# A change to a kernel

A Trainium2 kernel in raw Bass. Each change is traced through the code before it is run; then its result is given, and at the end why.

## The inputs

From the reference program:

~~~python
kernel_name = 'mk_vit_tower_d1_tok_img1024_r4_126472'
~~~

The reference program's inputs, by name, type and shape:

~~~text
x: float32 [16, 4, 128, 256]
L0_tok_w1: float32 [32, 128]
L0_tok_b1: float32 [32]
L0_tok_w2: float32 [512, 32]
L0_tok_b2: float32 [512]
L0_attn_Wq: float32 [256, 256]
L0_attn_Wk: float32 [256, 256]
L0_attn_Wv: float32 [256, 256]
L0_attn_Wo: float32 [256, 256]
L0_attn_rel_emb: float32 [32, 16]
L0_ffn_Wg: float32 [256, 8]
L0_ffn_bg: float32 [8]
L0_ffn_W1: float32 [8, 256, 1024]
L0_ffn_b1: float32 [8, 1024]
L0_ffn_W2: float32 [8, 1024, 256]
L0_ffn_b2: float32 [8, 256]
~~~

## The kernel

This version passes the check below. Parts that the changes do not touch are left out, as marked.

~~~python
from contextlib import ExitStack
import numpy as np
import concourse.bass as bass
from concourse import mybir
F32 = mybir.dt.float32
I32 = mybir.dt.int32
ALU = mybir.AluOpType
ACT = mybir.ActivationFunctionType
AX = mybir.AxisListType
P = 128
B, G, S, D = 16, 4, 128, 256
DC = D // P
HEADS, HD = 16, 16
HPC = P // HD
CH = 4
NCH = HEADS // CH
TOKH = 32
E, H, TOPK = 8, 1024, 2
HC = H // P
BUCKETS, MAX_DIST = 32, 128
LN_EPS = 1e-5
GATE_EPS = 1e-12
NG = 4
N_TOK = B * S
SLOTS = N_TOK * TOPK
TILES = SLOTS // P + E - 1
REGION = N_TOK + P
LROWS = (E * REGION + P) // P
FOLD = 16
META = 4
HIGHEST = 3.0e38
def relative_buckets():
    r = np.arange(-(S - 1), S)
    half, exact = BUCKETS // 2, BUCKETS // 4
    far = np.maximum(np.abs(r), 1).astype(np.float32) / np.float32(exact)
    far = np.log(far) / np.float32(np.log(MAX_DIST / exact)) * np.float32(half - exact)
    far = np.minimum(exact + far.astype(np.int32), half - 1)
    bucket = np.where(r > 0, half, 0) + np.where(np.abs(r) < exact, np.abs(r), far)
    return (np.arange(BUCKETS)[:, None] == bucket[None, :]).astype(np.float32)
def vit_layer_kernel(nc, x, tok_w1, tok_b1, tok_w2, tok_b2, Wq, Wk, Wv, Wo, rel_emb,
                     Wg, bg, W1, b1, W2, b2, out):
    rel_hot = nc.inline_tensor(relative_buckets(), "rel_hot").ap()
    NREL = 2 * S - 1
    rel_dram = nc.dram_tensor("rel_dram", [HEADS, NREL + 1], F32)
    xn_dram = nc.dram_tensor("xn_dram", [N_TOK, D], F32)
    meta_dram = nc.dram_tensor("meta_dram", [E * REGION + P, META], F32)
    y_dram = nc.dram_tensor("y_dram", [SLOTS + P, D], F32)
    with ExitStack() as ctx:
        def sb(name, shape, dt=F32):
            return ctx.enter_context(nc.sbuf_tensor(name, shape, dt))
        def ps(name):
            return ctx.enter_context(nc.psum_tensor(name, [P, 512], F32))
        def sem(name):
            return ctx.enter_context(nc.semaphore(name))
        w1s = sb("w1s", [P, E * DC * H])
        xw2 = sb("xw2", [P, B * G * D])
        x_v = xw2[:, :].rearrange("p (b g d) -> p b g d", b=B, g=G)
        h_all = sb("h_all", [P, B * D])
        relb = sb("relb", [P, HEADS * S])
        kbd = sb("kbd", [P, DC * HPC * S])
        v_s = sb("v_s", [P, D])
        ctx_n = sb("ctx_n", [P, D])
        prob = [sb(f"prob{i}", [P, HEADS * S]) for i in range(2)]
        pT = [sb(f"pT{i}", [P, CH * S]) for i in range(2)]
        wT = [sb(f"wT{i}", [P, DC * D]) for i in range(4)]
# ... lines 66 to 72 left out
        before = sb("before", [P, P])
# ... lines 74 to 93 left out
        seen = sb("seen", [P, E])
        pos = sb("pos", [P, NG * TOPK], I32)
        meta = sb("meta", [P, NG * TOPK * META])
        e_minus = sb("e_minus", [P, E])
        e_base = sb("e_base", [P, E])
        tokid = sb("tokid", [P, B])
        b1T = sb("b1T", [P, E * HC])
        c_n = sb("c_n", [1, E])
# ... lines 102 to 115 left out
        rel_mirror = kbd
        mirror = xn1[:, 0:P]
        sel = w1s[:, (E - 1) * DC * H:E * DC * H]
        w2T_tok = sel[0:TOKH, 0:G * P]
        w1T_tok = sel[:, 512:512 + TOKH]
        tl, te = sel[:, 576:576 + G * B], sel[:, 640:640 + G * B]
        xsum, tmx, tsm, trc = (sel[:, 704 + i * B:704 + (i + 1) * B] for i in range(4))
        tokh = sel[0:TOKH, 768:768 + B]
        padrecs = sel[:, 800:800 + LROWS * META]
        fold = w1s[:, (E - 2) * DC * H:(E - 1) * DC * H]
        folded = sel[:, 1540:1540 + B * FOLD]
        pad_slot = sel[:, 1400:1400 + LROWS].bitcast(I32)
        hpre = prob[0][:, 0:H]
        hT = prob[0][:, H:2 * H]
        xs = prob[1][:, 0:D]
        xsT = prob[1][:, D:2 * D]
        ysum = prob[1][:, 2 * D:3 * D]
        yout = prob[1][:, 3 * D:4 * D]
        ypair = w1s[:, 0:B * TOPK * D]
        metas = kbd[:, 0:TILES * META]
        c_ge, c_gt, c_w = (kbd[0:1, 256 + i * TILES * E:][:, 0:n] for i, n in enumerate(
            (TILES * E, TILES * E, E * E)))
        c_e, c_pass, c_in, c_ok, c_row = (kbd[0:1, 1280 + i * TILES:1280 + (i + 1) * TILES] for i in range(5))
        tile_no = kbd[0:1, 1536:1536 + TILES]
        incl = kbd[0:1, 1600:1600 + E * E]
        psS = [ps("psS0"), ps("psS1")]
        psP = [ps("psP0"), ps("psP1")]
        psQK = ps("psQK")
        psVO = ps("psVO")
        psCX = ps("psCX")
        psG = ps("psG")
        LGC, RKC = DC * S, DC * S + E
        x_in = [sem(f"x_in{i}") for i in range(B // NG)]
        small_in, relemb_in = sem("small_in"), sem("relemb_in")
        relrow_out = sem("relrow_out")
        rel_in = sem("rel_in")
        w1_in = sem("w1_in")
# ... lines 153 to 158 left out
        dv_const = sem("dv_const")
        setup_ps = sem("setup_ps")
        setup_sb = sem("setup_sb")
        rel_ps = sem("rel_ps")
        rel_sb = sem("rel_sb")
        xsum_ok, xpart, xpart_ok = sem("xsum_ok"), sem("xpart"), sem("xpart_ok")
        tokh_ps, tokh_sb = sem("tokh_ps"), sem("tokh_sb")
        tl_ps, tl_step, te_sb = sem("tl_ps"), sem("tl_step"), sem("te_sb")
        tok_first = sem("tok_first")
        tok_acc = sem("tok_acc")
        ln1, ln1_pow = sem("ln1"), sem("ln1_pow")
        cxT_ps, cxT_sb = sem("cxT_ps"), sem("cxT_sb")
        qk_ps, v_ps = sem("qk_ps"), sem("v_ps")
        qk_sb, v_sb = sem("qk_sb"), sem("v_sb")
        k_sb = [sem("k_sb0"), sem("k_sb1")]
        s_ps, s_min, s_exp, s_rcp = (sem(n) for n in ("s_ps", "s_min", "s_exp", "s_rcp"))
        pT_ps, pT_sb, pv_ps = sem("pT_ps"), sem("pT_sb"), sem("pv_ps")
        ctx_ok, o_ps, h2_sb = sem("ctx_ok"), sem("o_ps"), sem("h2_sb")
        ln2, ln2_pow, xn2_out = sem("ln2"), sem("ln2_pow"), sem("xn2_out")
        x2T_ps, x2T_sb, lg_ps, lg_sb = sem("x2T_ps"), sem("x2T_sb"), sem("lg_ps"), sem("lg_sb")
        gate_step, gate_exp, gate_exp_in = sem("gate_step"), sem("gate_exp"), sem("gate_exp_in")
        recs_out = sem("recs_out")
        rank_ps, pos_ok, scat = sem("rank_ps"), sem("pos_ok"), sem("scat")
        cnt_ps, cnt_step, tables_ok = sem("cnt_ps"), sem("cnt_step"), sem("tables_ok")
        pad_ok, pad_out, metas_in = sem("pad_ok"), sem("pad_out"), sem("metas_in")
        tok_now_ok, x_gath = sem("tok_now_ok"), sem("x_gath")
        xsT_ps, xsT_sb = sem("xsT_ps"), sem("xsT_sb")
        hid_ps, hid_sb = sem("hid_ps"), sem("hid_sb")
        hT_ps, hT_sb = sem("hT_ps"), sem("hT_sb")
        y_ps, y_step, y_sb, y_scat = sem("y_ps"), sem("y_step"), sem("y_sb"), sem("y_scat")
        pair_in = [sem(f"pair_in{i}") for i in range(B // NG)]
        add_step, fin_ok, fin_out = sem("add_step"), sem("fin_ok"), sem("fin_out")
        LN1_N = 4
        LN2_N = 4
        GATE_N = 28
        PICKS_AT = 25
        def hcol(b, n=1):
            return h_all[:, bass.ds(b * D, n * D)]
        def chunks(t, n, w):
            return t.rearrange("p (n w) -> p n w", n=n, w=w)
        def over(t, n):
            return t.unsqueeze(2).to_broadcast([t.shape[0], t.shape[1], n])
        def under(t, n):
            return t.unsqueeze(1).to_broadcast([t.shape[0], n, t.shape[1]])
        def later(b, n=0):
            return not isinstance(b, int) or b > n
        def mask_keys(eng, b, c):
            eng.wait_ge(qk_sb, b + 1)
            if later(b):
                eng.wait_ge(s_ps, NCH * b)
            eng.tensor_tensor(
                chunks(kbd[:, c * HPC * S:(c + 1) * HPC * S], HPC, S),
                under(qkT[:, (DC + c) * S:(DC + c + 1) * S], HPC), over(hmask[:, :], S), ALU.mult) \
                .then_inc(k_sb[c], 1)
        def own_wait(eng):
            eng.sem_inc(waited[eng.engine], 1)
        def part(t, a, b):
            return t.rearrange("p (g b) -> p g b", g=G)[:, :, a:b]
        block = ctx.enter_context(nc.Block())
        @block.sync
        def _(sp):
            for t, w in enumerate((Wq, Wk, Wv, Wo)):
                sp.dma_start(chunks(w_raw[t], DC, D), w.rearrange("(c p) i -> p c i", p=P)) \
                    .then_inc(small_in, 16)
            for b in range(B):
                if b == NG:
                    sp.wait_ge(relrow_out, 16)
                sp.dma_start(x_v[:, b], x[b].rearrange("g c d -> c g d")).then_inc(x_in[b // NG], 16)
            w1_v = w1s[:, :].rearrange("p (e c h) -> p e c h", e=E, c=DC)
            for e in range(E):
                if e == E - 2:
                    sp.wait_ge(xpart_ok, B // NG - 1)
                if e == E - 1:
                    sp.wait_ge(tl_step, 12)
                    sp.wait_ge(pad_out, 16)
                sp.dma_start(w1_v[:, e], W1[e].rearrange("(c p) h -> p c h", p=P)).then_inc(w1_in, 16)
            w2_e = xw2[:, :].rearrange("p (e c d) -> p e c d", e=E, c=HC)
            def store_xn2(b):
                sp.wait_ge(ln2, LN2_N * (b + 1))
                sp.dma_start(xn_dram.ap()[bass.ds(b * S, S), :], xn2[:, :]).then_inc(xn2_out, 16)
            with sp.Fori(0, E) as e:
                sp.wait_ge(tok_acc, (G - 1) * (2 * e + 2))
                sp.dma_start(w2_e[:, bass.ds(e, 1)], W2[bass.ds(e, 1)].rearrange(
                    "e (c p) d -> p e c d", p=P)).then_inc(w2_in, 16)
                for u in range(2):
                    store_xn2(2 * e + u)
            sp.wait_ge(s_min, NCH * B)
            sp.dma_start(relb[:, 0:E * D], b2.rearrange("e d -> (e d)").partition_broadcast(P)) \
                .then_inc(b2_in, 16)
            sp.wait_ge(tables_ok, 1)
            sp.wait_ge(scat, 16 * TOPK * B)
            def load_records(j):
                row = sp.value_load(tile_row[0:1, bass.ds(j, 1)], min_val=0, max_val=E * REGION)
                sp.dma_start(metas[:, bass.ds(j * META, META)],
                             meta_dram.ap()[bass.ds(row, P), :]).then_inc(metas_in, 16)
            load_records(0)
            with sp.Fori(1, TILES) as j:
                sp.wait_ge(metas_in, 16 * j)
                load_records(j)
            sp.wait_ge(y_scat, 16 * TILES)
            sp.wait_ge(hid_ps, TILES)
            y_pairs = y_dram.ap()[0:SLOTS, :].rearrange("(b p k) d -> p b (k d)", p=P, k=TOPK)
            y_v = ypair.rearrange("p (b n) -> p b n", b=B)
            for i in range(B // NG):
                sp.dma_start(y_v[:, NG * i:NG * i + NG], y_pairs[:, NG * i:NG * i + NG]) \
                    .then_inc(pair_in[i], 16)
            out_v = out.rearrange("b p d -> p b d")
            h_v = h_all[:, :].rearrange("p (b d) -> p b d", b=B)
            for i in range(B // NG):
                sp.wait_ge(fin_ok, i + 1)
                sp.dma_start(out_v[:, NG * i:NG * i + NG], h_v[:, NG * i:NG * i + NG]) \
                    .then_inc(fin_out, 16)
            sp.wait_ge(fin_out, 16 * (B // NG))
        @block.gpsimd
        def _(pool):
            pool.sem_inc(recs_out, 1)
            pool.memset(ident[:, :], 0.0).then_inc(gp_const, 1)
            pool.memset(mirror, 0.0).then_inc(gp_const, 1)
            pool.memset(before[:, :], 1.0).then_inc(gp_const, 1)
            pool.memset(hmask[:, :], -float(HD) ** -0.5).then_inc(gp_const, 1)
            pool.memset(padrecs[:, :], 0.0).then_inc(gp_const, 1)
            pool.wait_ge(gp_const, 5)
            pool.affine_select(out=ident[:, :], in_=ident[:, :], compare_op=ALU.not_equal, fill=1.0,
                               base=0, pattern=[[-1, P]], channel_multiplier=1).then_inc(gp_const, 1)
            pool.affine_select(out=mirror, in_=mirror, compare_op=ALU.not_equal, fill=1.0,
                               base=-(P - 1), pattern=[[1, P]], channel_multiplier=1).then_inc(gp_const, 1)
            pool.affine_select(out=before[:, :], in_=before[:, :], compare_op=ALU.is_gt, fill=0.0,
                               base=0, pattern=[[1, P]], channel_multiplier=-1).then_inc(gp_const, 1)
            pool.affine_select(out=hmask[:, :], in_=hmask[:, :], compare_op=ALU.is_ge, fill=0.0,
                               base=0, pattern=[[-HD, HPC]], channel_multiplier=1).then_inc(gp_const, 1)
            pool.iota(pad_slot, pattern=[[1, LROWS]], base=0, channel_multiplier=LROWS) \
                .then_inc(gp_const, 1)
            pool.iota(e_minus[:, :], pattern=[[1, E]], base=-E, channel_multiplier=0,
                      allow_small_or_imprecise_dtypes=True).then_inc(gp_const, 1)
            pool.iota(e_base[:, :], pattern=[[REGION, E]], base=0, channel_multiplier=0,
                      allow_small_or_imprecise_dtypes=True).then_inc(gp_const, 1)
            pool.iota(tokid[:, :], pattern=[[S, B]], base=0, channel_multiplier=1,
                      allow_small_or_imprecise_dtypes=True).then_inc(gp_const, 1)
            pool.wait_ge(gp_const, 9)
# ... lines 298 to 300 left out
            pool.wait_ge(pad_ok, 2)
            pool.dma_start(meta_dram.ap().rearrange("(p n) w -> p (n w)", p=P), padrecs) \
                .then_inc(pad_out, 16)
            def rstd_of(i, ln, n, done):
                pool.wait_ge(ln, n)
                pool.wait_ge(dv_const, 1)
                pool.tensor_tensor(rstd[i][:, :], ve[i][:, :], minus_half[:, :], ALU.pow) \
                    .then_inc(done, 1)
            def scatter_records(g, a, b):
                pool.wait_ge(pos_ok, g + 2)
                pool.wait_ge(pad_out, 16)
                own_wait(pool)
                for i in range(a, b):
                    pool.indirect_dma_start(
                        out=meta_dram.ap()[:, :],
                        out_offset=bass.IndirectOffsetOnAxis(ap=pos[:, i:i + 1], axis=0),
                        in_=meta[:, i * META:(i + 1) * META], in_offset=None).then_inc(scat, 16)
            def records_out(g):
                pool.wait_ge(scat, 16 * NG * TOPK * (g + 1))
                pool.sem_inc(recs_out, 1)
            def step(i, front=True, late=True, nxt=True, batch=None, half=0):
                if nxt:
                    rstd_of(0, ln1, LN1_N * (i + 1) + 3, ln1_pow)
                if front:
                    mask_keys(pool, i, 1)
                if late:
                    rstd_of(1, ln2, LN2_N * (i - 2) + 3, ln2_pow)
                if batch is not None:
                    scatter_records(batch, half * NG, (half + 1) * NG)
                    if half == TOPK - 1:
                        records_out(batch)
            def group(g, last=False):
                step(g * NG + 6)
                step(g * NG + 7, nxt=not last)
                step(g * NG + 8, front=not last, nxt=not last, batch=g, half=0)
                step(g * NG + 9, front=not last, nxt=not last, batch=g, half=1)
            fold_steps = [0]
            def fold_images(n):
                pool.wait_ge(x_in[n], 16 * NG)
                if n > 1:
                    pool.wait_ge(xpart_ok, n - 1)
                src, w = chunks(xw2[:, n * NG * G * D:(n + 1) * NG * G * D], NG, G * D), G * D // 2
                part_sums = chunks(fold, NG, w)
                while w >= FOLD:
                    dst = part_sums[:, :, 0:w] if w > FOLD else chunks(folded, B, FOLD)[:, n * NG:(n + 1) * NG]
                    i = pool.tensor_tensor(dst, src[:, :, 0:w], src[:, :, w:2 * w], ALU.add)
                    if w > FOLD:
                        i.then_inc(xpart, 1)
# ... lines 349 to 364 left out
            pool.iota(tile_no, pattern=[[1, TILES]], base=0, channel_multiplier=0,
                      allow_small_or_imprecise_dtypes=True).then_inc(gp_late, 1)
            pool.memset(incl, 1.0).then_inc(gp_late, 1)
            pool.wait_ge(gp_late, 2)
            pool.affine_select(out=incl, in_=incl, compare_op=ALU.is_ge, fill=0.0, base=0,
                               pattern=[[1, E], [-1, E]], channel_multiplier=0).then_inc(gp_late, 1)
            scatter_records(B // NG - 1, 0, NG * TOPK)
            def gather(j):
                pool.wait_ge(tok_now_ok, j + 1)
                own_wait(pool)
                pool.indirect_dma_start(
                    out=xs, out_offset=None, in_=xn_dram.ap()[:, :],
                    in_offset=bass.IndirectOffsetOnAxis(ap=tok_now[:, 0:1], axis=0)) \
                    .then_inc(x_gath, 16)
            def scatter(j):
                pool.wait_ge(y_sb, j + 2)
                own_wait(pool)
                pool.indirect_dma_start(
                    out=y_dram.ap()[:, :],
                    out_offset=bass.IndirectOffsetOnAxis(ap=dst_now[:, 0:1], axis=0),
                    in_=yout, in_offset=None).then_inc(y_scat, 16)
            pool.wait_ge(xn2_out, 16 * B)
            gather(0)
            pool.wait_ge(xsT_ps, 1)
            gather(1)
            pool.wait_ge(xsT_ps, 2)
            gather(2)
            with pool.Fori(1, TILES - 2) as j:
                pool.wait_ge(xsT_ps, j + 2)
                gather(j + 2)
                scatter(j - 1)
            scatter(TILES - 3)
            scatter(TILES - 2)
            scatter(TILES - 1)
        @block.scalar
        def _(act):
            act.dma_start(rel_hot_s, rel_hot).then_inc(relemb_in, 16)
            act.dma_start(rel_emb_s, rel_emb).then_inc(relemb_in, 16)
            act.dma_start(tok_w1_raw, tok_w1).then_inc(small_in, 16)
            act.dma_start(chunks(tok_w2_raw, G, TOKH), tok_w2.rearrange("(c g) h -> c g h", g=G)) \
                .then_inc(small_in, 16)
            act.dma_start(tb1[:, :], tok_b1.unsqueeze(1)).then_inc(small_in, 16)
            act.dma_start(tb2[:, :], tok_b2.rearrange("(c g) -> c g", g=G)).then_inc(small_in, 16)
            act.dma_start(b1_raw, b1.rearrange("e (c p) -> (e c) p", p=P)).then_inc(small_in, 16)
            act.dma_start(chunks(wg_s[:, :], DC, E), Wg.rearrange("(c p) e -> p c e", p=P)) \
                .then_inc(small_in, 16)
            act.dma_start(bg_s[:, :], bg.partition_broadcast(P)).then_inc(small_in, 16)
            act.wait_ge(rel_ps, 1)
            act.copy(rel_rows, psG[0:HEADS, 0:NREL]).then_inc(rel_sb, 1)
            act.wait_ge(rel_sb, 1)
            act.dma_start(rel_dram.ap()[:, 0:NREL], rel_rows).then_inc(relrow_out, 16)
            act.wait_ge(relrow_out, 16)
            act.dma_start(chunks(rel_mirror[:, :], HEADS, S),
                          bass.AP(rel_dram, 0, [(1, P), (NREL + 1, HEADS), (1, S)])) \
                .then_inc(rel_in, 16)
            def select_hidden(n, a, b):
                act.wait_ge(tokh_ps, n + 1)
                act.activation(tokh[:, a:b], psG[0:TOKH, 256 + a:256 + b], ACT.Gelu_apprx_tanh,
                               bias=tb1[:, 0:1], scale=1.0 / D).then_inc(tokh_sb, 1)
            def select_exps(n, a, b):
                act.wait_ge(tl_step, 6 * n + 3)
                act.activation(part(te, a, b), part(tl, a, b), ACT.Exp).then_inc(te_sb, 1)
            def first_group(b):
                act.wait_ge(tl_step, 6 if isinstance(b, int) and b < NG else 12)
                act.activation(hcol(b), xw2[:, bass.ds(b * (G * D), D)], ACT.Copy,
                               scale=tsel[:, bass.ds(b, 1)]).then_inc(tok_first, 1)
            def cxT_evac(b):
                act.wait_ge(cxT_ps, b + 1)
                if later(b):
                    act.wait_ge(v_ps, min(b, B) if isinstance(b, int) else b)
                if isinstance(b, int) and b > B:
                    act.wait_ge(o_ps, b - 2)
                lo = 0 if later(b, 1) else DC * S
                hi = DC * S if isinstance(b, int) and b >= B else 2 * DC * S
                act.copy(cxT[:, lo:hi], psCX[:, lo:hi]).then_inc(cxT_sb, 1)
            def qk_evac(b):
                act.wait_ge(qk_ps, b + 1)
                if later(b):
                    act.wait_ge(s_ps, NCH * b)
                act.copy(qkT[:, :], psQK[:, :]).then_inc(qk_sb, 1)
            def pT_evac(b, c):
                act.wait_ge(pT_ps, NCH * b + c + 1)
                if isinstance(b, int) and b == 0 and c < 2:
                    pass
                else:
                    act.wait_ge(pv_ps, NCH * b + c - 1)
                act.copy(pT[c % 2][:, :], psP[c % 2][:, :]).then_inc(pT_sb, 1)
# ... lines 452 to 463 left out
            def v_evac(b):
                act.wait_ge(v_ps, b + 1)
                if later(b):
                    act.wait_ge(pv_ps, NCH * b)
                if later(b, 1):
                    act.wait_ge(h2_sb, b - 1)
                act.copy(v_s[:, :], psVO[:, 0:D]).then_inc(v_sb, 1)
            def x2T_evac(b):
                act.wait_ge(x2T_ps, b + 1)
                if not (isinstance(b, int) and b == 0):
                    act.wait_ge(lg_ps, b)
                act.copy(x2T[:, :], psG[:, 0:DC * S]).then_inc(x2T_sb, 1)
            def step(i, u, front=True, back=True, late=True, nxt=True, batch=None):
                if nxt:
                    first_group(i + 1)
# ... lines 479 to 501 left out
            def gate_exps(g):
                act.wait_ge(gate_exp_in, g + 1)
                act.activation(gt["e"][:, :], gt["d"][:, :], ACT.Exp).then_inc(gate_exp, 1)
# ... lines 505 to 515 left out
            def group(g, last=False):
                step(g * NG + 6, 0, batch=g)
                step(g * NG + 7, 1, nxt=not last)
                step(g * NG + 8, 0, front=not last, nxt=not last)
                step(g * NG + 9, 1, front=not last, back=not last, nxt=not last)
# ... lines 521 to 527 left out
            def hidden_activation(j):
                e = act.value_load(tile_e[0:1, bass.ds(j, 1)], min_val=0, max_val=E - 1)
                act.wait_ge(y_ps, j + 1)
                for c in range(HC):
                    if c % 4 == 0:
                        act.wait_ge(hT_ps, 2 * j + c // 4 + 1)
                    i = act.activation(hT[:, c * P:(c + 1) * P], psP[c // 4][:, c % 4 * P:(c % 4 + 1) * P],
                                       ACT.Gelu, bias=b1T[:, bass.ds(e * HC + c, 1)])
                    if c % 4 == 3:
                        i.then_inc(hT_sb, 1)
# ... lines 538 to 541 left out
        def _(pe):
# ... lines 543 to 566 left out
            def select_hiddens(n, a, b):
                pe.wait_ge(xsum_ok, n + 1)
                pe.wait_ge(rel_sb, 1)
                pe.matmul(psG[0:TOKH, 256 + a:256 + b], w1T_tok[:, :], xsum[:, a:b], start=True, stop=True) \
                    .then_inc(tokh_ps, 1)
            def select_logits(n, a, b):
                pe.wait_ge(tokh_sb, n + 1)
                for g in range(G):
                    i = pe.matmul(psG[:, 288 + g * B + a:288 + g * B + b], w2T_tok[:, g * P:(g + 1) * P],
                                  tokh[:, a:b], start=True, stop=True)
                i.then_inc(tl_ps, 1)
# ... lines 578 to 601 left out
            def project_v(b):
                if later(b):
                    pe.wait_ge(v_sb, b)
                if later(b, 2):
                    pe.wait_ge(h2_sb, b - 2)
                for ic in range(DC):
                    i = pe.matmul(psVO[:, 0:D], x1T[:, ic * S:(ic + 1) * S], wT[2][:, ic * D:(ic + 1) * D],
                                  start=(ic == 0), stop=(ic == DC - 1))
                i.then_inc(v_ps, 1)
            def scores(b, c):
                if c % 2 == 0:
                    pe.wait_ge(k_sb[c // 2], b + 1)
                if isinstance(b, int) and b == 0 and c < 2:
                    pe.wait_ge(rel_sb, 5)
                else:
                    pe.wait_ge(s_min, NCH * b + c - 1)
                w = c // (NCH // DC)
                pe.matmul(psS[c % 2][:, :], qkT[:, w * S:(w + 1) * S], kbd[:, c * CH * S:(c + 1) * CH * S],
                          start=True, stop=True).then_inc(s_ps, 1)
            def context(b, u, c):
                pe.wait_ge(s_exp, NCH * b + c + 1)
                if c >= 2 or later(b):
                    pe.wait_ge(pT_sb, NCH * b + c - 1)
                pr = prob[u % 2]
                for n in range(CH):
                    h = c * CH + n
                    i = pe.transpose(psP[c % 2][:, n * S:(n + 1) * S], pr[:, h * S:(h + 1) * S], ident[:, :])
                i.then_inc(pT_ps, 1)
            def values(b, c):
                if c == 0:
                    pe.wait_ge(v_sb, b + 1)
                    pe.wait_ge(cxT_sb, min(b + 2, B + 1) if isinstance(b, int) else b + 2)
                pe.wait_ge(pT_sb, NCH * b + c + 1)
                for n in range(CH):
                    h = c * CH + n
                    i = pe.matmul(psCX[:, h * HD:(h + 1) * HD], pT[c % 2][:, n * S:(n + 1) * S],
                                  v_s[:, h * HD:(h + 1) * HD], start=True, stop=True)
                i.then_inc(pv_ps, 1)
            def out_project(b):
                pe.wait_ge(cxT_sb, b + 3)
                pe.wait_ge(v_sb, min(b + 2, B) if isinstance(b, int) else b + 2)
                if later(b):
                    pe.wait_ge(h2_sb, b)
                for ic in range(DC):
                    i = pe.matmul(psVO[:, D:2 * D], ctxT[:, ic * S:(ic + 1) * S], wT[3][:, ic * D:(ic + 1) * D],
                                  start=(ic == 0), stop=(ic == DC - 1))
                i.then_inc(o_ps, 1)
            def turn_xn2(b, batch):
                pe.wait_ge(ln2, LN2_N * (b + 1))
                if isinstance(b, int) and b == 0:
                    pe.wait_ge(tl_step, 1)
# ... lines 653 to 661 left out
            def gate_logits(b):
                pe.wait_ge(x2T_sb, b + 1)
                for c in range(DC):
                    i = pe.matmul(psG[:, LGC:LGC + E], x2T[:, c * S:(c + 1) * S], wg_s[:, c * E:(c + 1) * E],
                                  start=(c == 0), stop=(c == DC - 1))
                i.then_inc(lg_ps, 1)
            def ranks(g, last):
                pe.wait_ge(gate_step, GATE_N * g + PICKS_AT)
                pe.wait_ge(lg_sb, last)
                pe.matmul(psG[:, RKC:RKC + NG * E], before[:, :], gt["m"][:, :], start=True, stop=False)
                pe.matmul(psG[:, RKC:RKC + NG * E], ones[:, :], gt["pre"][:, :], start=False, stop=True) \
                    .then_inc(rank_ps, 1)
            def step(i, u, front=True, back=True, late=True, nxt=True, batch=None):
                if front:
                    project_qk(i)
# ... lines 677 to 720 left out
            def group(g, last=False):
                step(g * NG + 6, 0)
                step(g * NG + 7, 1, nxt=not last)
                step(g * NG + 8, 0, front=not last, nxt=not last, batch=g)
                step(g * NG + 9, 1, front=not last, back=not last, nxt=not last)
# ... lines 726 to 731 left out
            def turn_xs(j):
                pe.wait_ge(x_gath, 16 * (j + 1))
                pe.wait_ge(xsT_sb, j)
                for c in range(DC):
                    i = pe.transpose(psQK[:, c * P:(c + 1) * P], xs[:, c * P:(c + 1) * P], ident[:, :])
                i.then_inc(xsT_ps, 1)
            def hidden(j, e):
                pe.wait_ge(xsT_sb, j + 1)
                pe.wait_ge(hid_sb, j)
                for n in range(2):
                    for c in range(DC):
                        i = pe.matmul(psS[n][:, :], xsT[:, c * P:(c + 1) * P],
                                      w1s[:, bass.ds(e * (DC * H) + (c * H + n * 512), 512)],
                                      start=(c == 0), stop=(c == DC - 1))
                i.then_inc(hid_ps, 1)
            def turn_hidden(j):
                pe.wait_ge(hid_sb, j + 1)
                pe.wait_ge(hT_sb, 2 * j)
                for c in range(HC):
                    i = pe.transpose(psP[c // 4][:, c % 4 * P:(c % 4 + 1) * P], hpre[:, c * P:(c + 1) * P],
                                     ident[:, :])
                    if c % 4 == 3:
                        i.then_inc(hT_ps, 1)
            def second(j, e):
                pe.wait_ge(hT_sb, 2 * j + 2)
                pe.wait_ge(y_step, j + 1)
                for c in range(HC):
                    i = pe.matmul(psVO[:, 0:D], hT[:, c * P:(c + 1) * P],
                                  xw2[:, bass.ds(e * (HC * D) + c * D, D)],
                                  start=(c == 0), stop=(c == HC - 1))
                i.then_inc(y_ps, 1)
            def expert(j):
                return pe.value_load(tile_e[0:1, bass.ds(j, 1)], min_val=0, max_val=E - 1)
            pe.wait_ge(w1_in, 16 * E)
            pe.wait_ge(w2_in, 16 * E)
# ... lines 767 to 772 left out
                hidden(j, expert(j))
                turn_xs(j + 1)
                second(j - 1, expert(j - 1))
                turn_hidden(j)
            hidden(TILES - 1, expert(TILES - 1))
            second(TILES - 2, expert(TILES - 2))
            turn_hidden(TILES - 1)
            second(TILES - 1, expert(TILES - 1))
        @block.vector
        def _(dve):
            for s in (pos_ok, y_step, y_sb):
                dve.sem_inc(s, 1)
            dve.memset(minus_half[:, :], -0.5).then_inc(dv_const, 1)
            dve.memset(ones[:, :], 1.0)
            dve.memset(seen[:, :], 0.0).then_inc(dv_const, 1)
            dve.wait_ge(gp_const, 14)
            dve.tensor_scalar(pad_slot, pad_slot, P - 1, None, ALU.bitwise_and).then_inc(pad_ok, 1)
            dve.wait_ge(pad_ok, 1)
            dve.tensor_scalar(chunks(padrecs, LROWS, META)[:, :, 2:3], pad_slot.unsqueeze(2), float(SLOTS),
                              None, ALU.add).then_inc(pad_ok, 1)
            for t in range(4):
                dve.wait_ge(setup_ps, t + 1)
                dve.tensor_copy(wT[t][:, :], (psS + psP)[t][:, :]).then_inc(setup_sb, 1)
            dve.wait_ge(setup_ps, 5)
            dve.tensor_copy(w1T_tok[:, :], psQK[:, 0:TOKH])
            dve.tensor_copy(b1T[:, :], psQK[:, P:P + E * HC]).then_inc(setup_sb, 1)
            dve.wait_ge(setup_ps, 6)
            dve.tensor_copy(w2T_tok[:, :], psVO[0:TOKH, :]).then_inc(setup_sb, 1)
            dve.wait_ge(x_in[0], 16 * NG)
            dve.tensor_reduce(xsum[:, 0:NG], chunks(xw2[:, 0:NG * G * D], NG, G * D), AX.X, ALU.add) \
                .then_inc(xsum_ok, 1)
            for c in range(NCH):
                dve.wait_ge(rel_ps, c + 2)
                dve.tensor_scalar(relb[:, c * 512:(c + 1) * 512], (psS + psP)[c][:, :], -1.0, None,
                                  ALU.mult).then_inc(rel_sb, 1)
            def select_weights(n, a, b):
                k = 6 * n
                tl_v, te_v, ts_v = (part(t, a, b) for t in (tl, te, tsel[:, :]))
                by_image = lambda t: t.rearrange("p g b -> p b g")
                dve.wait_ge(tl_ps, n + 1)
                dve.tensor_tensor(tl_v, part(psG[:, 288:288 + G * B], a, b), over(tb2[:, :], b - a), ALU.add) \
                    .then_inc(tl_step, 1)
                dve.wait_ge(tl_step, k + 1)
# ... lines 816 to 818 left out
                dve.wait_ge(te_sb, n + 1)
                dve.tensor_reduce(tsm[:, a:b], by_image(te_v), AX.X, ALU.add).then_inc(tl_step, 1)
                dve.wait_ge(tl_step, k + 4)
                dve.reciprocal(trc[:, a:b], tsm[:, a:b]).then_inc(tl_step, 1)
                dve.wait_ge(tl_step, k + 5)
                dve.tensor_tensor(ts_v, te_v, under(trc[:, a:b], G), ALU.mult).then_inc(tl_step, 1)
                dve.wait_ge(tl_step, k + 6)
            def norm_stats(i, src, sm, n):
                own_wait(dve)
                dve.bn_stats(st[i][:, :], src).then_inc(sm, 1)
                dve.wait_ge(sm, n + 1)
                own_wait(dve)
                dve.bn_aggr(mv[i][:, :], st[i][:, :]).then_inc(sm, 1)
                dve.wait_ge(sm, n + 2)
                dve.tensor_scalar(ve[i][:, :], mv[i][:, 1:2], LN_EPS, None, ALU.add).then_inc(sm, 1)
            def norm_out(i, src, sm, powd, b, dst):
                dve.wait_ge(powd, b + 1)
                dve.tensor_scalar(dst, src, mv[i][:, 0:1], rstd[i][:, 0:1], ALU.subtract, ALU.mult) \
                    .then_inc(sm, 1)
            def select_groups(b):
                dve.wait_ge(tok_first, b + 1)
                for g in range(1, G):
                    if g > 1:
                        dve.wait_ge(tok_acc, (G - 1) * b + g - 1)
                    dve.scalar_tensor_tensor(out=hcol(b), in0=xw2[:, bass.ds(b * (G * D) + g * D, D)],
                                             scalar=tsel[:, bass.ds(b + g * B, 1)], in1=hcol(b),
                                             op0=ALU.mult, op1=ALU.add).then_inc(tok_acc, 1)
                dve.wait_ge(tok_acc, (G - 1) * (b + 1))
                norm_stats(0, hcol(b), ln1, LN1_N * b)
            def first_norm(b):
                if not (isinstance(b, int) and b == 0):
                    dve.wait_ge(cxT_ps, b)
                else:
                    dve.wait_ge(rel_ps, 1 + NCH)
                norm_out(0, hcol(b), ln1, ln1_pow, b, xn1[:, :])
# ... lines 854 to 867 left out
            def reciprocals(b, u):
                dve.wait_ge(s_exp, NCH * (b + 1))
                if later(b):
                    dve.wait_ge(ctx_ok, b)
                dve.reciprocal(srcp[:, :], ssum[:, HEADS * u:HEADS * (u + 1)]).then_inc(s_rcp, 1)
            def normalise(b):
                dve.wait_ge(s_rcp, b + 1)
                dve.wait_ge(pv_ps, NCH * (b + 1))
                if later(b):
                    dve.wait_ge(cxT_ps, b + 2)
                dve.tensor_tensor(chunks(ctx_n[:, :], HEADS, HD), chunks(psCX[:, 0:D], HEADS, HD),
                                  over(srcp[:, :], HD), ALU.mult).then_inc(ctx_ok, 1)
            def residual(b):
                dve.wait_ge(o_ps, b + 1)
                dve.wait_ge(v_ps, min(b + 3, B) if isinstance(b, int) else b + 3)
                dve.tensor_tensor(hcol(b), hcol(b), psVO[:, D:2 * D], ALU.add).then_inc(h2_sb, 1)
                dve.wait_ge(h2_sb, b + 1)
                norm_stats(1, hcol(b), ln2, LN2_N * b)
            def second_norm(b):
                if not (isinstance(b, int) and b == 0):
                    dve.wait_ge(xn2_out, 16 * b)
                    dve.wait_ge(x2T_ps, b)
                norm_out(1, hcol(b), ln2, ln2_pow, b, xn2[:, :])
            def keep_logits(b):
                dve.wait_ge(lg_ps, b + 1)
                dve.tensor_copy(lg_all[:, bass.ds(b * E, E)], psG[:, LGC:LGC + E]).then_inc(lg_sb, 1)
            def gv(n):
                return chunks(gt[n][:, :], NG, E)
            def counted(g, k0):
                k = [k0]
                def then(ins):
                    ins.then_inc(gate_step, 1)
                    k[0] += 1
                    dve.wait_ge(gate_step, GATE_N * g + k[0])
                return then, k
            def gate_inputs(g):
                then, k = counted(g, 0)
                dve.wait_ge(lg_sb, NG * (g + 1))
                then(dve.tensor_tensor(gv("lg"), chunks(lg_all[:, bass.ds(g * (NG * E), NG * E)], NG, E),
                                       under(bg_s[:, :], NG), ALU.add))
                then(dve.tensor_reduce(gs["mx"][:, :], gv("lg"), AX.X, ALU.max))
                dve.tensor_tensor(gv("d"), gv("lg"), over(gs["mx"][:, :], E), ALU.subtract) \
                    .then_inc(gate_exp_in, 1)
                assert k[0] == 2, k
            def gates(g):
                then, k = counted(g, 2)
                dve.wait_ge(gate_exp, g + 1)
                then(dve.tensor_reduce(gs["s"][:, :], gv("e"), AX.X, ALU.add))
                then(dve.reciprocal(gs["rc"][:, :], gs["s"][:, :]))
                then(dve.tensor_tensor(gv("g"), gv("e"), over(gs["rc"][:, :], E), ALU.mult))
                assert k[0] == 5, k
            def pick(then, src, top, index, hot):
                then(dve.tensor_reduce(gs[top][:, :], gv(src), AX.X, ALU.max))
                then(dve.tensor_tensor(gv("eq"), gv(src), over(gs[top][:, :], E), ALU.is_equal))
                then(dve.tensor_tensor(gv("c"), gv("eq"), under(e_minus[:, :], NG), ALU.mult))
                then(dve.tensor_reduce(gs[index][:, :], gv("c"), AX.X, ALU.min))
                then(dve.tensor_tensor(gv(hot), under(e_minus[:, :], NG), over(gs[index][:, :], E),
                                       ALU.is_equal))
            def first_pick(g):
                then, k = counted(g, 5)
                pick(then, "g", "m1", "i1", "h1")
                assert k[0] == 10, k
            def second_pick(g):
                then, k = counted(g, 10)
                then(dve.scalar_tensor_tensor(out=gt["g2"][:, :], in0=gt["h1"][:, :], scalar=-4.0,
                                              in1=gt["g"][:, :], op0=ALU.mult, op1=ALU.add))
                pick(then, "g2", "m2", "i2", "h2")
                assert k[0] == 16, k
            def records(g):
                then, k = counted(g, 16)
                then(dve.tensor_tensor(gs["gs"][:, :], gs["m1"][:, :], gs["m2"][:, :], ALU.add))
                then(dve.tensor_scalar(gs["gm"][:, :], gs["gs"][:, :], GATE_EPS, None, ALU.max))
                then(dve.reciprocal(gs["gr"][:, :], gs["gm"][:, :]))
                if later(g):
                    dve.wait_ge(recs_out, g + 1)
                rec = meta[:, :].rearrange("p (n k w) -> p n k w", n=NG, k=TOPK)
                for t, top in enumerate(("m1", "m2")):
                    dve.tensor_copy(rec[:, :, t, 0], tokid[:, bass.ds(g * NG, NG)])
                    dve.tensor_tensor(rec[:, :, t, 1], gs[top][:, :], gs["gr"][:, :], ALU.mult)
                    dve.tensor_scalar(rec[:, :, t, 2], tokid[:, bass.ds(g * NG, NG)], float(TOPK), float(t),
                                      ALU.mult, ALU.add)
                    dve.tensor_scalar(rec[:, :, t, 3], gs[top][:, :], 0.0, None, ALU.mult)
                assert k[0] == 19, k
            def picks(g):
                then, k = counted(g, 19)
                then(dve.tensor_tensor(gt["m"][:, :], gt["h1"][:, :], gt["h2"][:, :], ALU.add))
                then(dve.tensor_copy(gt["pre"][:, 0:E], seen[:, :]))
                for n in range(NG - 1):
                    then(dve.tensor_tensor(gt["pre"][:, (n + 1) * E:(n + 2) * E], gt["pre"][:, n * E:(n + 1) * E],
                                           gt["m"][:, n * E:(n + 1) * E], ALU.add))
                then(dve.tensor_tensor(seen[:, :], gt["pre"][:, (NG - 1) * E:NG * E],
                                       gt["m"][:, (NG - 1) * E:NG * E], ALU.add))
                assert k[0] == PICKS_AT, k
            def rows(g):
                then, k = counted(g, PICKS_AT)
                dve.wait_ge(rank_ps, g + 1)
                then(dve.tensor_tensor(gv("d"), chunks(psG[:, RKC:RKC + NG * E], NG, E),
                                       under(e_base[:, :], NG), ALU.add))
                dve.tensor_tensor(gt["eq"][:, :], gt["d"][:, :], gt["h1"][:, :], ALU.mult)
                then(dve.tensor_tensor(gt["c"][:, :], gt["d"][:, :], gt["h2"][:, :], ALU.mult))
                dve.tensor_reduce(gs["mx"][:, :], gv("eq"), AX.X, ALU.add)
                then(dve.tensor_reduce(gs["s"][:, :], gv("c"), AX.X, ALU.add))
                pos_v = pos[:, :].rearrange("p (n k) -> p n k", k=TOPK)
                dve.tensor_copy(pos_v[:, :, 0], gs["mx"][:, :])
                dve.tensor_copy(pos_v[:, :, 1], gs["s"][:, :]).then_inc(pos_ok, 1)
                assert k[0] == GATE_N, k
            def step(i, u, front=True, back=True, late=True, nxt=True, gate=None, pick_=None, place=None):
                if nxt:
                    select_groups(i + 1)
                if gate is not None:
                    gate_inputs(gate)
                if front:
                    mask_keys(dve, i, 0)
                if pick_ is not None:
                    second_pick(pick_)
                if late:
                    residual(i - 2)
                if nxt:
                    first_norm(i + 1)
                if place is not None:
                    rows(place)
                if back:
# ... lines 990 to 997 left out
                if front:
                    biased(i, u, 2)
                    biased(i, u, 3)
                if gate is not None:
                    gates(gate)
                    first_pick(gate)
# ... lines 1004 to 1020 left out
            def group(g, last=False):
                step(g * NG + 6, 0, gate=g)
                step(g * NG + 7, 1, nxt=not last, pick_=g)
                step(g * NG + 8, 0, front=not last, nxt=not last, place=g)
                step(g * NG + 9, 1, front=not last, back=not last, nxt=not last)
# ... lines 1026 to 1037 left out
            def then(ins):
                ins.then_inc(cnt_step, 1)
                n[0] += 1
                dve.wait_ge(cnt_step, n[0])
# ... lines 1042 to 1057 left out
            then(dve.tensor_tensor(c_in[:, :], tile_no[:, :], c_pass[:, :], ALU.subtract))
            then(dve.tensor_tensor(c_in[:, :], c_in[:, :], c_ok[:, :], ALU.mult))
            then(dve.scalar_tensor_tensor(out=c_row[:, :], in0=c_e[:, :], scalar=float(REGION), in1=c_in[:, :],
                                          op0=ALU.mult, op1=ALU.add))
            dve.tensor_copy(tile_row[:, :], c_row[:, :]).then_inc(tables_ok, 1)
            def token_numbers(j):
                dve.wait_ge(metas_in, 16 * (j + 1))
                dve.tensor_copy(tok_now[:, :], metas[:, bass.ds(j * META, 1)]).then_inc(tok_now_ok, 1)
            def xs_evac(j):
                dve.wait_ge(xsT_ps, j + 1)
                dve.wait_ge(hid_ps, j)
                dve.tensor_copy(xsT, psQK[:, 0:D]).then_inc(xsT_sb, 1)
            def hid_evac(j):
                dve.wait_ge(hid_ps, j + 1)
                dve.wait_ge(hT_ps, 2 * j)
                for n in range(2):
                    i = dve.tensor_copy(hpre[:, n * 512:(n + 1) * 512], psS[n][:, :])
                i.then_inc(hid_sb, 1)
            def result(j, e):
                dve.wait_ge(y_ps, j + 2)
                dve.wait_ge(y_sb, j + 1)
                dve.tensor_tensor(ysum, psVO[:, 0:D], relb[:, bass.ds(e * D, D)], ALU.add).then_inc(y_step, 1)
                dve.wait_ge(y_step, j + 2)
                if not (isinstance(j, int) and j == 0):
                    dve.wait_ge(y_scat, 16 * j)
                dve.tensor_copy(dst_now[:, :], metas[:, bass.ds(j * META + 2, 1)])
                dve.tensor_scalar(yout, ysum, metas[:, bass.ds(j * META + 1, 1)], None, ALU.mult) \
                    .then_inc(y_sb, 1)
            def expert(j):
                return dve.value_load(tile_e[0:1, bass.ds(j, 1)], min_val=0, max_val=E - 1)
            dve.wait_ge(tables_ok, 1)
            dve.wait_ge(b2_in, 16)
            def next_tokens(j):
                dve.wait_ge(x_gath, 16 * j)
                token_numbers(j)
# ... lines 1093 to 1095 left out
            hid_evac(0)
            next_tokens(2)
            xs_evac(1)
            hid_evac(1)
            next_tokens(3)
            xs_evac(2)
            result(0, expert(0))
            with dve.Fori(2, TILES - 2) as j:
                hid_evac(j)
                next_tokens(j + 2)
                xs_evac(j + 1)
                result(j - 1, expert(j - 1))
            hid_evac(TILES - 2)
            xs_evac(TILES - 1)
            result(TILES - 3, expert(TILES - 3))
            hid_evac(TILES - 1)
            result(TILES - 2, expert(TILES - 2))
            result(TILES - 1, expert(TILES - 1))
            for i in range(B // NG):
                a, n_ = NG * i, NG
                pair = ypair[:, a * TOPK * D:(a + n_) * TOPK * D].rearrange(
                    "p (b k d) -> p b k d", b=n_, k=TOPK)
                hv = h_all[:, a * D:(a + n_) * D].rearrange("p (b d) -> p b d", b=n_)
                dve.wait_ge(pair_in[i], 16)
                dve.tensor_tensor(hv, hv, pair[:, :, 0], ALU.add).then_inc(add_step, 1)
                dve.wait_ge(add_step, i + 1)
                dve.tensor_tensor(hv, hv, pair[:, :, 1], ALU.add).then_inc(fin_ok, 1)
_INS = ['x', 'L0_tok_w1', 'L0_tok_b1', 'L0_tok_w2', 'L0_tok_b2', 'L0_attn_Wq', 'L0_attn_Wk', 'L0_attn_Wv',
        'L0_attn_Wo', 'L0_attn_rel_emb', 'L0_ffn_Wg', 'L0_ffn_bg', 'L0_ffn_W1', 'L0_ffn_b1', 'L0_ffn_W2',
        'L0_ffn_b2']
def kernel(**inputs):
    import concourse.bacc as bacc
    from concourse.bass_utils import run_bass_kernel_spmd
    nc = bacc.Bacc("TRN2", target_bir_lowering=False, num_devices=1)
    arrays, args = {}, []
    for name in _INS:
        a = np.ascontiguousarray(inputs[name])
        arrays[f"in_{name}"] = a
        args.append(nc.dram_tensor(f"in_{name}", a.shape, mybir.dt.from_np(a.dtype), kind="ExternalInput").ap())
    args.append(nc.dram_tensor("out_0", (B, S, D), F32, kind="ExternalOutput").ap())
    vit_layer_kernel(nc, *args)
    r = run_bass_kernel_spmd(nc, [arrays], core_ids=[0])
    return r.results[0]["out_0"]
~~~

## The check

Each version is built for the chip and then run in the instruction-level simulator with its race detector on. The run must end, and the outputs must be finite and agree with the reference within bounds. A version can fail by a data race, a semaphore race, a deadlock, NaN or inf, wrong values, a read of memory that it has not written, or a refusal by the build. The simulator fills memory that was never written with NaN and refuses most reads of bytes that still belong to an earlier tile.

## Change 1, to the kernel above

~~~diff
--- before.py
+++ after.py
@@ -44,7 +44,7 @@
     rel_dram = nc.dram_tensor("rel_dram", [HEADS, NREL + 1], F32)
     xn_dram = nc.dram_tensor("xn_dram", [N_TOK, D], F32)
     meta_dram = nc.dram_tensor("meta_dram", [E * REGION + P, META], F32)
-    y_dram = nc.dram_tensor("y_dram", [SLOTS + P, D], F32)
+    sum_dram = nc.dram_tensor("sum_dram", [N_TOK + P, D], F32)
     with ExitStack() as ctx:
         def sb(name, shape, dt=F32):
             return ctx.enter_context(nc.sbuf_tensor(name, shape, dt))
@@ -131,7 +131,6 @@
         xsT = prob[1][:, D:2 * D]
         ysum = prob[1][:, 2 * D:3 * D]
         yout = prob[1][:, 3 * D:4 * D]
-        ypair = w1s[:, 0:B * TOPK * D]
         metas = kbd[:, 0:TILES * META]
         c_ge, c_gt, c_w = (kbd[0:1, 256 + i * TILES * E:][:, 0:n] for i, n in enumerate(
             (TILES * E, TILES * E, E * E)))
@@ -174,7 +173,7 @@
         s_ps, s_min, s_exp, s_rcp = (sem(n) for n in ("s_ps", "s_min", "s_exp", "s_rcp"))
         pT_ps, pT_sb, pv_ps = sem("pT_ps"), sem("pT_sb"), sem("pv_ps")
         ctx_ok, o_ps, h2_sb = sem("ctx_ok"), sem("o_ps"), sem("h2_sb")
-        ln2, ln2_pow, xn2_out = sem("ln2"), sem("ln2_pow"), sem("xn2_out")
+        ln2, ln2_pow, xn2_out, h_out = sem("ln2"), sem("ln2_pow"), sem("xn2_out"), sem("h_out")
         x2T_ps, x2T_sb, lg_ps, lg_sb = sem("x2T_ps"), sem("x2T_sb"), sem("lg_ps"), sem("lg_sb")
         gate_step, gate_exp, gate_exp_in = sem("gate_step"), sem("gate_exp"), sem("gate_exp_in")
         recs_out = sem("recs_out")
@@ -186,8 +185,7 @@
         hid_ps, hid_sb = sem("hid_ps"), sem("hid_sb")
         hT_ps, hT_sb = sem("hT_ps"), sem("hT_sb")
         y_ps, y_step, y_sb, y_scat = sem("y_ps"), sem("y_step"), sem("y_sb"), sem("y_scat")
-        pair_in = [sem(f"pair_in{i}") for i in range(B // NG)]
-        add_step, fin_ok, fin_out = sem("add_step"), sem("fin_ok"), sem("fin_out")
+        fin_out = sem("fin_out")
         LN1_N = 4
         LN2_N = 4
         GATE_N = 28
@@ -236,12 +234,14 @@
             def store_xn2(b):
                 sp.wait_ge(ln2, LN2_N * (b + 1))
                 sp.dma_start(xn_dram.ap()[bass.ds(b * S, S), :], xn2[:, :]).then_inc(xn2_out, 16)
+                sp.dma_start(sum_dram.ap()[bass.ds(b * S, S), :], hcol(b)).then_inc(h_out, 16)
             with sp.Fori(0, E) as e:
                 sp.wait_ge(tok_acc, (G - 1) * (2 * e + 2))
                 sp.dma_start(w2_e[:, bass.ds(e, 1)], W2[bass.ds(e, 1)].rearrange(
                     "e (c p) d -> p e c d", p=P)).then_inc(w2_in, 16)
                 for u in range(2):
                     store_xn2(2 * e + u)
+            sp.dma_start(sum_dram.ap()[N_TOK:N_TOK + P, :], hcol(B - 1)).then_inc(h_out, 16)
             sp.wait_ge(s_min, NCH * B)
             sp.dma_start(relb[:, 0:E * D], b2.rearrange("e d -> (e d)").partition_broadcast(P)) \
                 .then_inc(b2_in, 16)
@@ -256,19 +256,12 @@
                 sp.wait_ge(metas_in, 16 * j)
                 load_records(j)
             sp.wait_ge(y_scat, 16 * TILES)
-            sp.wait_ge(hid_ps, TILES)
-            y_pairs = y_dram.ap()[0:SLOTS, :].rearrange("(b p k) d -> p b (k d)", p=P, k=TOPK)
-            y_v = ypair.rearrange("p (b n) -> p b n", b=B)
-            for i in range(B // NG):
-                sp.dma_start(y_v[:, NG * i:NG * i + NG], y_pairs[:, NG * i:NG * i + NG]) \
-                    .then_inc(pair_in[i], 16)
-            out_v = out.rearrange("b p d -> p b d")
-            h_v = h_all[:, :].rearrange("p (b d) -> p b d", b=B)
-            for i in range(B // NG):
-                sp.wait_ge(fin_ok, i + 1)
-                sp.dma_start(out_v[:, NG * i:NG * i + NG], h_v[:, NG * i:NG * i + NG]) \
-                    .then_inc(fin_out, 16)
-            sp.wait_ge(fin_out, 16 * (B // NG))
+            out_v = out.rearrange("b p d -> (b p) d")
+            rows_ = N_TOK // 4
+            for i in range(4):
+                sp.dma_start(out_v[i * rows_:(i + 1) * rows_, :],
+                             sum_dram.ap()[i * rows_:(i + 1) * rows_, :]).then_inc(fin_out, 16)
+            sp.wait_ge(fin_out, 16 * 4)
         @block.gpsimd
         def _(pool):
             pool.sem_inc(recs_out, 1)
@@ -380,9 +373,10 @@
                 pool.wait_ge(y_sb, j + 2)
                 own_wait(pool)
                 pool.indirect_dma_start(
-                    out=y_dram.ap()[:, :],
+                    out=sum_dram.ap()[:, :],
                     out_offset=bass.IndirectOffsetOnAxis(ap=dst_now[:, 0:1], axis=0),
-                    in_=yout, in_offset=None).then_inc(y_scat, 16)
+                    in_=yout, in_offset=None, compute_op=ALU.add).then_inc(y_scat, 16)
+            pool.wait_ge(h_out, 16 * (B + 1))
             pool.wait_ge(xn2_out, 16 * B)
             gather(0)
             pool.wait_ge(xsT_ps, 1)
@@ -788,7 +782,7 @@
             dve.wait_ge(gp_const, 14)
             dve.tensor_scalar(pad_slot, pad_slot, P - 1, None, ALU.bitwise_and).then_inc(pad_ok, 1)
             dve.wait_ge(pad_ok, 1)
-            dve.tensor_scalar(chunks(padrecs, LROWS, META)[:, :, 2:3], pad_slot.unsqueeze(2), float(SLOTS),
+            dve.tensor_scalar(chunks(padrecs, LROWS, META)[:, :, 2:3], pad_slot.unsqueeze(2), float(N_TOK),
                               None, ALU.add).then_inc(pad_ok, 1)
             for t in range(4):
                 dve.wait_ge(setup_ps, t + 1)
@@ -944,8 +938,7 @@
                 for t, top in enumerate(("m1", "m2")):
                     dve.tensor_copy(rec[:, :, t, 0], tokid[:, bass.ds(g * NG, NG)])
                     dve.tensor_tensor(rec[:, :, t, 1], gs[top][:, :], gs["gr"][:, :], ALU.mult)
-                    dve.tensor_scalar(rec[:, :, t, 2], tokid[:, bass.ds(g * NG, NG)], float(TOPK), float(t),
-                                      ALU.mult, ALU.add)
+                    dve.tensor_copy(rec[:, :, t, 2], tokid[:, bass.ds(g * NG, NG)])
                     dve.tensor_scalar(rec[:, :, t, 3], gs[top][:, :], 0.0, None, ALU.mult)
                 assert k[0] == 19, k
             def picks(g):
@@ -1111,15 +1104,6 @@
             hid_evac(TILES - 1)
             result(TILES - 2, expert(TILES - 2))
             result(TILES - 1, expert(TILES - 1))
-            for i in range(B // NG):
-                a, n_ = NG * i, NG
-                pair = ypair[:, a * TOPK * D:(a + n_) * TOPK * D].rearrange(
-                    "p (b k d) -> p b k d", b=n_, k=TOPK)
-                hv = h_all[:, a * D:(a + n_) * D].rearrange("p (b d) -> p b d", b=n_)
-                dve.wait_ge(pair_in[i], 16)
-                dve.tensor_tensor(hv, hv, pair[:, :, 0], ALU.add).then_inc(add_step, 1)
-                dve.wait_ge(add_step, i + 1)
-                dve.tensor_tensor(hv, hv, pair[:, :, 1], ALU.add).then_inc(fin_ok, 1)
 _INS = ['x', 'L0_tok_w1', 'L0_tok_b1', 'L0_tok_w2', 'L0_tok_b2', 'L0_attn_Wq', 'L0_attn_Wk', 'L0_attn_Wv',
         'L0_attn_Wo', 'L0_attn_rel_emb', 'L0_ffn_Wg', 'L0_ffn_bg', 'L0_ffn_W1', 'L0_ffn_b1', 'L0_ffn_W2',
         'L0_ffn_b2']
~~~

### Trace

1. Hunks in order.
   - `y_dram` [4224, 256] becomes `sum_dram` [N_TOK + P, D] = [2176, 256].
   - `ypair`, a view of `w1s`, goes.
   - Semaphore `h_out` is added. `pair_in` (four), `add_step` and `fin_ok` go; `fin_out` stays.
   - `store_xn2(b)` gains a DMA of `hcol(b)` into rows b*128 to b*128+127 of `sum_dram`. After the loop, `hcol(B - 1)` goes into rows 2048 to 2175.
   - The SP tail drops the wait on `hid_ps`, the pair loads and the `fin_ok` waits. Four DRAM-to-DRAM copies of 512 rows write `out`.
   - The Pool scatter targets `sum_dram` with `compute_op=ALU.add`, and Pool waits `h_out` >= 16 * 17 = 272 before the first gather.
   - Pad records get the base 2048 instead of 4096.
   - Record field 2 becomes a copy of `tokid`.
   - The final DVE adds go.

2. Is `hcol(b)` final when SP copies it? SP waits `ln2 >= 4 * (b + 1)`. `norm_stats(1, ...)` gives three increments and `norm_out` the fourth. Before them DVE runs `residual(b)`, which increments `h2_sb` and waits `h2_sb >= b + 1`. For b=0 the wait is 4, for b=7 it is 32, for b=15 it is 64. The printed writers of `hcol(b)` are `first_group`, `select_groups` and `residual`, all earlier for that b. The later writer, the closing DVE add, is removed, so no write meets the DMA's read.

3. Does the extra DMA disturb the reuse of `xn2`? `second_norm(b)` waits `xn2_out >= 16 * b`. Only the `xn2` DMA increments `xn2_out`; the new one increments `h_out`. The counts are unchanged.

4. Can `h_out` be met early, since many DMAs share it? Increments are 16 from the loop (8 trips of 2) plus 1 after it, 17 DMAs, 272 in all. The only wait is 272, the full total. The Trainium skill's DMA page warns that a partial count can be filled by a later DMA's engines; a wait on the full total has no such gap. The last DMA reads `hcol(15)`, and SP has already waited `ln2 >= 64` in trip e=7, u=1. Its destination [128, 256] matches its source.

5. Could the Pool wait deadlock? It stands just before `pool.wait_ge(xn2_out, 16 * B)`. SP issues all 17 copies before its waits on `s_min`, `tables_ok` and `scat`. The last copy follows the loop with no further wait, and Pool has already issued its last `scatter_records`. No cycle appears.

6. Do two accumulating DMAs overlap on a token's row? A token appears in two experts' tiles, so the same row is read and rewritten by two scatters. `scatter(j)` waits `y_sb >= j + 2`, with `y_sb` seeded to 1. `result(j)` gives increment j+2 only after `dve.wait_ge(y_scat, 16 * j)` for j > 0.
   - j=0: `result(0)` raises `y_sb` to 2 and scatter 0 goes out.
   - j=1: DVE waits `y_scat >= 16`, so scatter 0 has fully landed, then raises `y_sb` to 3.
   - j=20: it waits 320, all of scatters 0 to 19.
   - j=38: it waits 608.
   At most one scatter is ever in flight, so 16*j is exact. The wait that protected `yout` and `dst_now` also orders the read-modify-writes.

7. Are indices unique inside one scatter? The same page says that repeated indices in an accumulating scatter lose addends. A tile holds 128 consecutive `meta_dram` rows of one expert. `second_pick` subtracts 4 at `h1`, so a token's second expert differs from its first and the token occurs at most once per expert. Pad records hold `pad_slot & 127` plus 2048. `pad_slot` is LROWS*p + n, the row number in the layout `(p n) w`. A window of 128 consecutive rows has distinct residues, and pad destinations are 2048 or more while real ones are below 2048. No repetition follows.

8. Do pad rows harm? Field 1 is 0, so `yout` is finite times 0. Field 0 is 0, so `xn_dram` row 0 is gathered, written by then. The pad destinations 2048 to 2175 lie within 2176 rows and hold `hcol(15)`, so the accumulate reads written finite data.

9. Would a surplus tile add a real tile twice? TILES = 32 + 7 = 39, and fewer may be needed. Formerly repeating a tile was harmless; with an add it doubles. `c_row = c_e * REGION + c_in`, and `c_in` is multiplied by `c_ok`. If `c_e` is 8 for a surplus tile, its row is 8*2176 = 17408, the spare block of 128 pad rows. The lines computing `c_e` and `c_ok` are left out. The printed bounds `max_val=E * REGION` and the P extra rows of `meta_dram` fit a spare-block scheme, since the last expert's own row never needs 17408. The printed lines show no doubling.

10. Record field 2: `tokid` is F32 and `meta` is F32, values up to 2047, exact. `dst_now` is still copied from column `j * META + 2`. Both records of a token now name its own row, so out = h + both weighted results, as before.

11. The SP tail: `y_scat >= 16 * 39 = 624` is the total, so all scatters have landed. The initial copies precede them through Pool's `h_out` wait, so SP's read of `sum_dram` is ordered after both kinds of write. `(b p) d` gives [2048, 256]; four quarters of 512 rows cover it, and `fin_out >= 64` is the sum of four. The removed `hid_ps` wait guarded `w1s` against `ypair` loads that no longer exist.

12. Is the accumulate legal? The skill's DMA page puts accumulate on the GpSimd queue, and the scatter is issued there, F32 to F32. The Trainium skill does not say how the builder names the argument. The HWDGE copies neither cast nor accumulate.

13. Weighing: the riskiest new access is the read-modify-write of `sum_dram` by successive scatters, closed by `dve.wait_ge(y_scat, 16 * j)` in `result`. Initialisation is closed by `pool.wait_ge(h_out, 16 * (B + 1))`. The remaining doubt is the unseen routing of surplus tiles. The forecast is that the version passes.

Verdict before the run: it passes the check (chance of passing: 85 in 100).

### Result

The version passed the check.

## Why change 1 passed

A near version produced NaN or inf:

~~~text
NonfiniteError: y_dram has 262144 nan elements, 100%
~~~

From that version to this one (the hunks that bear on the fault; 3 others are left out):

~~~diff
--- before.py
+++ after.py
@@ -45,5 +45,5 @@
     xn_dram = nc.dram_tensor("xn_dram", [N_TOK, D], F32)
     meta_dram = nc.dram_tensor("meta_dram", [E * REGION + P, META], F32)
-    y_dram = nc.dram_tensor("y_dram", [SLOTS + P, D], F32)
+    sum_dram = nc.dram_tensor("sum_dram", [N_TOK + P, D], F32)
     with ExitStack() as ctx:
         def sb(name, shape, dt=F32):
@@ -175,5 +174,5 @@
         pT_ps, pT_sb, pv_ps = sem("pT_ps"), sem("pT_sb"), sem("pv_ps")
         ctx_ok, o_ps, h2_sb = sem("ctx_ok"), sem("o_ps"), sem("h2_sb")
-        ln2, ln2_pow, xn2_out = sem("ln2"), sem("ln2_pow"), sem("xn2_out")
+        ln2, ln2_pow, xn2_out, h_out = sem("ln2"), sem("ln2_pow"), sem("xn2_out"), sem("h_out")
         x2T_ps, x2T_sb, lg_ps, lg_sb = sem("x2T_ps"), sem("x2T_sb"), sem("lg_ps"), sem("lg_sb")
         gate_step, gate_exp, gate_exp_in = sem("gate_step"), sem("gate_exp"), sem("gate_exp_in")
@@ -237,4 +235,5 @@
                 sp.wait_ge(ln2, LN2_N * (b + 1))
                 sp.dma_start(xn_dram.ap()[bass.ds(b * S, S), :], xn2[:, :]).then_inc(xn2_out, 16)
+                sp.dma_start(sum_dram.ap()[bass.ds(b * S, S), :], hcol(b)).then_inc(h_out, 16)
             with sp.Fori(0, E) as e:
                 sp.wait_ge(tok_acc, (G - 1) * (2 * e + 2))
@@ -243,4 +242,5 @@
                 for u in range(2):
                     store_xn2(2 * e + u)
+            sp.dma_start(sum_dram.ap()[N_TOK:N_TOK + P, :], hcol(B - 1)).then_inc(h_out, 16)
             sp.wait_ge(s_min, NCH * B)
             sp.dma_start(relb[:, 0:E * D], b2.rearrange("e d -> (e d)").partition_broadcast(P)) \
@@ -257,17 +257,10 @@
                 load_records(j)
             sp.wait_ge(y_scat, 16 * TILES)
-            sp.wait_ge(hid_ps, TILES)
-            y_pairs = y_dram.ap()[0:SLOTS, :].rearrange("(b p k) d -> p b (k d)", p=P, k=TOPK)
-            y_v = ypair.rearrange("p (b n) -> p b n", b=B)
-            for i in range(B // NG):
-                sp.dma_start(y_v[:, NG * i:NG * i + NG], y_pairs[:, NG * i:NG * i + NG]) \
-                    .then_inc(pair_in[i], 16)
-            out_v = out.rearrange("b p d -> p b d")
-            h_v = h_all[:, :].rearrange("p (b d) -> p b d", b=B)
-            for i in range(B // NG):
-                sp.wait_ge(fin_ok, i + 1)
-                sp.dma_start(out_v[:, NG * i:NG * i + NG], h_v[:, NG * i:NG * i + NG]) \
-                    .then_inc(fin_out, 16)
-            sp.wait_ge(fin_out, 16 * (B // NG))
+            out_v = out.rearrange("b p d -> (b p) d")
+            rows_ = N_TOK // 4
+            for i in range(4):
+                sp.dma_start(out_v[i * rows_:(i + 1) * rows_, :],
+                             sum_dram.ap()[i * rows_:(i + 1) * rows_, :]).then_inc(fin_out, 16)
+            sp.wait_ge(fin_out, 16 * 4)
         @block.gpsimd
         def _(pool):
@@ -381,7 +374,8 @@
                 own_wait(pool)
                 pool.indirect_dma_start(
-                    out=y_dram.ap()[:, :],
+                    out=sum_dram.ap()[:, :],
                     out_offset=bass.IndirectOffsetOnAxis(ap=dst_now[:, 0:1], axis=0),
                     in_=yout, in_offset=None, compute_op=ALU.add).then_inc(y_scat, 16)
+            pool.wait_ge(h_out, 16 * (B + 1))
             pool.wait_ge(xn2_out, 16 * B)
             gather(0)
@@ -789,5 +783,5 @@
             dve.tensor_scalar(pad_slot, pad_slot, P - 1, None, ALU.bitwise_and).then_inc(pad_ok, 1)
             dve.wait_ge(pad_ok, 1)
-            dve.tensor_scalar(chunks(padrecs, LROWS, META)[:, :, 2:3], pad_slot.unsqueeze(2), float(SLOTS),
+            dve.tensor_scalar(chunks(padrecs, LROWS, META)[:, :, 2:3], pad_slot.unsqueeze(2), float(N_TOK),
                               None, ALU.add).then_inc(pad_ok, 1)
             for t in range(4):
@@ -945,6 +939,5 @@
                     dve.tensor_copy(rec[:, :, t, 0], tokid[:, bass.ds(g * NG, NG)])
                     dve.tensor_tensor(rec[:, :, t, 1], gs[top][:, :], gs["gr"][:, :], ALU.mult)
-                    dve.tensor_scalar(rec[:, :, t, 2], tokid[:, bass.ds(g * NG, NG)], float(TOPK), float(t),
-                                      ALU.mult, ALU.add)
+                    dve.tensor_copy(rec[:, :, t, 2], tokid[:, bass.ds(g * NG, NG)])
                     dve.tensor_scalar(rec[:, :, t, 3], gs[top][:, :], 0.0, None, ALU.mult)
                 assert k[0] == 19, k
~~~

An accumulating scatter adds to whatever its destination holds, so every row of `sum_dram` that the final copies read needs a finite start value. `store_xn2` writes `hcol(b)` into rows 0 to 2047. The copy to `N_TOK:N_TOK + P` fills the pad rows. `pool.wait_ge(h_out, 16 * (B + 1))`, 272 for 17 copies, puts them all before the first scatter.

The near version already had `compute_op=ALU.add`, but targeted `y_dram`, which nothing printed initialises. Its destinations were `TOPK * token + t`, so each slot took NaN plus a result. The message's 262144 elements equal 4 * 128 * 2 * 256, likely the source of one `y_pairs` load of `NG` images. The simulator's NaN fill decides that run. On a chip the addend would be whatever the DRAM held (not run).

The second danger is new here: both experts of a token now add to one row. The DMA skill page says an accumulate overlapping another access of the same bytes loses writes, and requires a wait on the earlier DMA's semaphore. `dve.wait_ge(y_scat, 16 * j)`, before `result(j)` raises `y_sb`, allows one scatter in flight.

The trace in hindsight. The forecast was right. Steps 4 and 8 establish the initialised destination, the point on which the near version failed. Step 6 closes the lost-update risk: at j=20 the wait is 320, at j=38 it is 608, each the full count of the earlier scatters. Recounted: 17 copies give 272, 39 tiles give 624, and the spare block starts at 8 * 2176 = 17408. Step 9 rested on the left-out lines for `c_e` and `c_ok`; the pass settles, for the checked input, that no surplus tile visibly adds real records twice. Step 12's doubt about the argument name is settled too, since both versions built and ran with it.

To carry over. When a scatter from overwriting becomes accumulating, check that every destination row that is read afterwards is written and waited for before the first add. When several such DMAs share rows, check also that each waits for the full semaphore count of the one before, and that indices within one DMA are unique.
